# A change to a kernel

A Trainium2 kernel in raw Bass. Each change is traced through the code before it is run; then its result is given, and at the end why.

## The inputs

From the reference program:

~~~python
kernel_name = 'mk_decoder_preln_d1_seqx_r4_597c94'
~~~

The reference program's inputs, by name, type and shape:

~~~text
x: float32 [16, 256, 256]
ctx_1024: float32 [16, 256, 256]
mask_BxS2_bf0: bool [16, 256]
L0_attn_W_qk: float32 [256, 256]
L0_attn_W_v: float32 [256, 256]
L0_attn_alibi_slope: float32 [1]
L0_xattn_wq: float32 [256, 256]
L0_xattn_wk: float32 [256, 256]
L0_xattn_wv: float32 [256, 256]
L0_xattn_wfc: float32 [256, 256]
L0_ffn_w_gate: float32 [256, 8]
L0_ffn_w_gate_up: float32 [8, 256, 2048]
L0_ffn_w_down: float32 [8, 1024, 256]
~~~

## The kernel

This version passes the check below. Parts that the changes do not touch are left out, as marked.

~~~python
from contextlib import ExitStack
import numpy as np
import concourse.bass as bass
from concourse import mybir
F32 = mybir.dt.float32
F16 = mybir.dt.float16
U32 = mybir.dt.uint32
I32 = mybir.dt.int32
U8 = mybir.dt.uint8
ALU = mybir.AluOpType
ACT = mybir.ActivationFunctionType
AX = mybir.AxisListType
B, S, D = 16, 256, 256
P = 128
NT = S // P
NC = D // P
# ... lines 17 to 26 left out
SLOT = 128
STREAMS = 4
# ... lines 29 to 53 left out
def decoder_layer(nc, x, ctx_t_in, mask, mask_t_in, w_qk, w_v, slope, wq, wk, wv, wfc, w_gate, w_gu, w_down, out):
    with ExitStack() as stack:
# ... lines 56 to 123 left out
        count = sb("count", [1, E])
# ... lines 125 to 212 left out
        xn3_h = ab("xn3_h", [P, 2, NT, 2 * D], F16)
        xn3_t = ab("xn3_t", [P, NT, 2 * NC, P], F16)
# ... lines 215 to 219 left out
        rows = sb("rows", [P, STREAMS, 2 * D], F16)
        GAP = 2720
        sb("under_wfc", [P, GAP], U8)
        rows_t = sb("rows_t", [P, STREAMS, 2 * NC, SLOT], F16)
# ... lines 224 to 258 left out
        rows_set = sem("rows_set")
# ... lines 260 to 277 left out
        xn3_hi, xn3_lo, xn3t_in, gate_ps, gate_step, logits_sb, gexp_sb = map(
            sem, "xn3_hi xn3_lo xn3t_in gate_ps gate_step logits_sb gexp_sb".split())
# ... lines 280 to 286 left out
        rows_in, wgu_in, wd_in = sems("rows_in", STREAMS), sems("wgu_in", STREAMS), sems("wd_in", STREAMS)
        second_in = sems("second_in", 3)
        rows_t_in = sems("rows_t_in", STREAMS)
        gu_ps, silu_sb, act_sb = map(sem, "gu_ps silu_sb act_sb".split())
        ahi_sb, alo_sb, down_ps, y0_sb, y1_sb, act_used = map(sem, "ahi_sb alo_sb down_ps y0_sb y1_sb act_used".split())
        zeroed, pads_out, stream_out, k_zeroed, ones_set = map(sem, "zeroed pads_out stream_out k_zeroed ones_set".split())
        act_passed, vec_passed, pool_passed, sp_passed = map(sem, "act_passed vec_passed pool_passed sp_passed".split())
        block = stack.enter_context(nc.Block())
        CONST_LOADS = 2
        ROW_SETS = 2 * 3 + 1
        LN_STEPS = 2
        GATE_STEPS = 13
        PLACE_STEPS = 3
        def attention_loop(eng, first_fronts, iteration):
            first_fronts()
            iteration(0, 0, 0, False, True, True, True, True)
            with eng.Fori(0, 5) as i:
                iteration(2 * i + 1, 1, i, True, True, True, True, True)
                iteration(2 * i + 2, 0, i + 1, True, True, True, True, True)
            iteration(11, 1, 5, True, True, True, True, True)
            iteration(12, 0, 6, True, True, True, True, True)
            iteration(13, 1, 6, True, True, True, True, False)
        @block.sync
        def _(sp):
            def load_x(b, p):
                sp.dma_start(x_in[:, p], x[b].rearrange("(t p) d -> p t d", p=P)).then_inc(x_loaded[p], 16)
            def load_ctx(b, p):
                sp.dma_start(ctx_in[:, p], ctx_t_in[b].rearrange("(c p) q -> p c q", p=P)).then_inc(ctx_loaded[p], 16)
            def load_weight(i, w):
                sp.dma_start(w_raw[:, i], w.rearrange("(c p) n -> p c n", p=P)).then_inc(raw_loaded[i], 16)
            load_x(0, 0)
            load_weight(WQK, w_qk)
            load_ctx(0, 0)
            load_weight(WK, wk)
            load_weight(WV1, w_v)
            sp.dma_start(slope_sb[:], slope.rearrange("(a n) -> a n", a=1).to_broadcast([P, 1])
                         ).then_inc(slope_loaded, 16)
            load_x(1, 1)
            load_weight(WQ, wq)
            load_ctx(1, 1)
            load_weight(WV2, wv)
            sp.dma_start(mask_u8[:], mask).then_inc(consts_loaded, 16)
            sp.dma_start(mask_t8[:], mask_t_in.rearrange("(t p) b -> p t b", p=P)).then_inc(consts_loaded, 16)
            sp.dma_start(wg_sb[:], w_gate.rearrange("(c p) n -> p c n", p=P)).then_inc(gate_loaded, 16)
            load_weight(WFC, wfc)
            def store_stream(c):
                sp.wait_ge(x2_sb, c + 1)
                sp.dma_start(out[bass.ds(c * S, S)].rearrange("(t p) d -> p t d", p=P),
                             x_res[:, bass.ds(c * NT, NT)]).then_inc(stream_out, 16)
            def store_normed(c, p):
# ... lines 337 to 349 stand in the diff
                for i in range(CHUNKS):
                    q = p * CHUNKS + i
                    if q < GU_CHUNKS:
                        src = w_gu[bass.ds(k, 1), q // 2 * P:(q // 2 + 1) * P, q % 2 * CHUNK:(q % 2 + 1) * CHUNK
                                   ].rearrange("e p n -> p (e n)")
                        sp.dma_start(w_piece[:, p, i], src).then_inc(piece_in[p], 16)
                    else:
                        r = (q - GU_CHUNKS) * 4
                        src = w_down[bass.ds(k, 1), r * P:(r + 4) * P].rearrange("e (c p) n -> p (e c) n", p=P)
                        sp.dma_start(w_piece[:, p, i].rearrange("p (c n) -> p c n", c=4), src).then_inc(piece_in[p], 16)
            def store_pieces(b, k, p):
                sp.wait_ge(piece_split, CHUNKS * b + CHUNKS)
                for i in range(CHUNKS):
                    q = p * CHUNKS + i
                    if q < GU_CHUNKS:
                        to = gu_split[bass.ds(k, 1), :, :, q * CHUNK:(q + 1) * CHUNK]
                    else:
                        to = down_split[bass.ds(k, 1), :, :, (q - GU_CHUNKS) * CHUNK:(q - GU_CHUNKS + 1) * CHUNK]
                    sp.dma_start(to.rearrange("e p a n -> p (e a) n"), w_halves[:, i]).then_inc(piece_out, 16)
            load_pieces(0, 0, 0)
            sp.wait_ge(q_zeroed, 1)
            for p in range(2):
                sp.wait_ge(k_zeroed, p + 1)
                sp.dma_start(q_stack[MASK_ROW:MASK_ROW + 1, p], row_const[0:HJ, 0]).then_inc(rows_set, 16)
                for r in range(2):
                    sp.dma_start(k_stack[MAX_ROW + r:MAX_ROW + r + 1, p, r], row_const[0:HJ, 1]).then_inc(rows_set, 16)
            sp.wait_ge(mask_rows_set, 1)
            sp.dma_start(mask_rows, mask_h[:]).then_inc(rows_set, 16)
            for p in range(2):
                sp.sem_inc(normed_out[p], 16)
            sp.sem_inc(xn3t_in, 32)
            sp.wait_ge(zeroed, 1)
            sp.dma_start(normed[B * S:B * S + SLOT], xn3_h[:, 1, 0]).then_inc(pads_out, 16)
            sp.dma_start(out[B * S:B * S + SLOT], xn3_h[:, 1, 0].bitcast(F32)).then_inc(pads_out, 16)
            sp.wait_ge(rows_set, 16 * ROW_SETS)
            def stack_rows(n, p):
                if not isinstance(n, int) or n >= 2:
                    sp.wait_ge(st_ps, 16 * n - 16)
                sp.dma_start(q_stack[MAX_ROW:MAX_ROW + 2, p], row_const[:, 2]).then_inc(q_stacked[p], 16)
                sp.dma_start(k_stack[MASK_ROW:MASK_ROW + 1, p], mask_rows[bass.ds(n, 1)].to_broadcast([H, S])
                             ).then_inc(k_stacked[p], 16)
            def k_rows(half, at, p):
                for r in range(2):
                    o = at + HD * r
                    sp.dma_start(k_stack[o:o + HD, p, r], half[64 * r:64 * r + 64].rearrange("p c q -> p (c q)")
                                 ).then_inc(k_stacked[p], 16)
            def q_rows(half, at, p):
                sp.dma_start(q_stack[at:at + Q_ROWS, p], half[:].rearrange("p c q -> p (c q)")).then_inc(q_stacked[p], 16)
            def stack_k_hi(n, p):
                sp.wait_ge(khi_sb, n + 1)
                k_rows(k_hi, 0, p)
                k_rows(k_hi, Q_ROWS, p)
            def stack_k_lo(n, p):
                sp.wait_ge(klo_sb, n + 1)
                k_rows(k_lo, 2 * Q_ROWS, p)
            def stack_q_hi(n, p):
                sp.wait_ge(qhi_sb, n + 1)
                q_rows(q_hi, 0, p)
                q_rows(q_hi, 2 * Q_ROWS, p)
            def stack_q_lo(n, p):
                sp.wait_ge(qlo_sb, n + 1)
                q_rows(q_lo, Q_ROWS, p)
            def stack_max(s, p):
                sp.wait_ge(nmt_sb, s + 1)
                sp.dma_start(q_stack[MAX_ROW:MAX_ROW + 2, p], nmax_t[:]).then_inc(max_stacked[p], 16)
            def load_next(n, p):
                sp.wait_ge(x1_sb, n - 1)
                sp.wait_ge(ctxt_sb, n - 1)
                load_x(n, p)
                load_ctx(n, p)
            def load_gate_up(e, j, cond=None):
                sp.dma_start(wgu_sb[j][:], gu_split[bass.ds(e, 1)].rearrange("e p a n -> p (e a) n"), cond=cond
                             ).then_inc(wgu_in[j], 16)
            def load_down(e, j, cond=None):
                sp.dma_start(wd_sb[j][:], down_split[bass.ds(e, 1)].rearrange("e p a n -> p (e a) n"), cond=cond
                             ).then_inc(wd_in[j], 16)
            def iteration(b, p, h, c, t, s, f, n):
                if n:
# ... lines 428 to 434 stand in the diff
                    store_pieces(b + 2, h + 1, p)
                    stack_rows(b + 2, p)
                    stack_k_hi(b + 2, p)
                if s and f:
                    stack_max(b + 1, 1 - p)
                if f:
                    stack_k_lo(b + 2, p)
                    stack_q_hi(b + 2, p)
                    stack_q_lo(b + 2, p)
                if c:
                    store_normed(b - 1, 1 - p)
            def first_fronts():
                stack_rows(0, 0)
                stack_k_hi(0, 0)
                stack_k_lo(0, 0)
                load_next(2, 0)
                load_pieces(1, 0, 1)
                stack_rows(1, 1)
                stack_k_hi(1, 1)
                store_pieces(0, 0, 0)
                stack_q_hi(0, 0)
                stack_q_lo(0, 0)
                stack_k_lo(1, 1)
                load_next(3, 1)
                load_pieces(2, 1, 0)
                store_pieces(1, 0, 1)
                stack_max(0, 0)
                stack_q_hi(1, 1)
                stack_q_lo(1, 1)
            attention_loop(sp, first_fronts, iteration)
            def entries_at(s, j):
                row = sp.value_load(slot_tab[0:1, 0, bass.ds(s, 1)], min_val=0, max_val=DUMMY)
                sp.dma_start(slot_entry[:, bass.ds(s, 1)], entries[bass.ds(row, SLOT)].rearrange("(t p) w -> p t w", p=P)
                             ).then_inc(entry_in[j], 16)
            def half_entries_at(s, j):
                for h in range(2):
                    row = sp.value_load(half_tab[0:1, 0, s - FULL, h:h + 1], min_val=0, max_val=DUMMY)
                    sp.dma_start(slot_entry[HALF * h:HALF * h + HALF, s:s + 1],
                                 entries[bass.ds(row, HALF)].rearrange("(t p) w -> p t w", p=HALF)
                                 ).then_inc(entry_in[j], 16)
                sp.dma_start(entry_b[:, s - FULL:s - FULL + 1],
                             entries[bass.ds(row, HALF)].rearrange("(t p) w -> p t w", p=HALF)
                             ).then_inc(entry_in[j], 16)
            def expert(s):
                if isinstance(s, int) and s >= FULL:
                    return sp.value_load(half_tab[0:1, 1, s - FULL, 0:1], min_val=0, max_val=E - 1)
                return sp.value_load(slot_tab[0:1, 1, bass.ds(s, 1)], min_val=0, max_val=E - 1)
            def other(s):
                if isinstance(s, int) and s >= FULL:
                    return sp.value_load(half_tab[0:1, 2, s - FULL, 0:1], min_val=0, max_val=1)
                return sp.value_load(slot_tab[0:1, 2, bass.ds(s, 1)], min_val=0, max_val=1)
            def load_second(m):
                e, i = sp.value_load(half_tab[0:1, 1, m, 1:2], min_val=0, max_val=E - 1), second_of(m)
                if m >= 3:
                    sp.wait_ge(gu_ps, FP * (FULL + m - 3) + FP)
                sp.dma_start(wgu_b[i], gu_split[bass.ds(e, 1)].rearrange("e p a n -> p (e a) n")).then_inc(second_in[i], 16)
                if m >= 3:
                    sp.wait_ge(down_ps, FULL + m - 3 + 1)
                sp.dma_start(wd_b[i], down_split[bass.ds(e, 1)].rearrange("e p a n -> p (e a) n")).then_inc(second_in[i], 16)
            def transpose_rows(j, g):
                sp.wait_ge(rows_in[j], 16 * g + 16)
                sp.sem_inc(sp_passed, 1)
                sp.dma_start_transpose(rows_t[:, j], rows[:, j]).then_inc(rows_t_in[j], 16)
            sp.wait_ge(table_sb, 1)
            sp.wait_ge(scattered[1], 64 * (EARLY_TOKENS // 2) + 16)
            sp.wait_ge(scattered[0], 64 * (EARLY_TOKENS - EARLY_TOKENS // 2))
            for j in range(STREAMS):
                entries_at(j, j)
            sp.wait_ge(piece_out, 16 * CHUNKS * B)
            first = expert(0)
            load_gate_up(first, 0)
            iteration(14, 0, 7, True, True, True, False, False)
            sp.wait_ge(row_sb, STREAMS)
            for j in range(STREAMS):
                entries_at(STREAMS + j, j)
            sp.wait_ge(max_stacked[1], 16 * (B // 2))
            load_down(first, 0)
            sp.wait_ge(exp_sb, 16 * (B - 1))
            transpose_rows(0, 0)
            transpose_rows(1, 0)
            def load_stream(j):
                e = expert(j)
                load_gate_up(e, j)
                load_down(e, j)
            load_stream(1)
            iteration(15, 1, 7, True, True, False, False, False)
            sp.wait_ge(x1_sb, B)
            sp.wait_ge(xn2t_lo, B)
            sp.wait_ge(ctxt_lo, B)
            sp.wait_ge(v2_ps, B)
            sp.wait_ge(qlo_sb, B)
            for p in range(2):
                sp.wait_ge(k_stacked[p], 16 * K_STACKS * (B // 2))
                sp.wait_ge(q_stacked[p], 16 * Q_STACKS * (B // 2))
            load_stream(2)
            transpose_rows(2, 0)
            transpose_rows(3, 0)
            load_stream(3)
            def slot(s, j, g, weights, ahead):
                if weights:
                    e, new = expert(s + STREAMS), other(s + STREAMS)
                    sp.wait_ge(gu_ps, FP * s + FP)
                    transpose_rows(j, g + 1)
                    load_gate_up(e, j, new)
                    sp.wait_ge(down_ps, s + 1)
                    load_down(e, j, new)
                if ahead:
                    sp.wait_ge(row_sb, s + STREAMS + 1)
                    if isinstance(s, int) and s + 2 * STREAMS >= FULL:
                        half_entries_at(s + 2 * STREAMS, j)
                    else:
                        entries_at(s + 2 * STREAMS, j)
# ... lines 547 to 553 stand in the diff
            for p in range(2):
                sp.wait_ge(scattered[p], 64 * (B // 2) + (16 if p == 1 else 0))
            def slots(g0, g1):
                with sp.Fori(g0, g1) as g:
                    for j in range(STREAMS):
                        slot(STREAMS * g + j, j, g, True, True)
            slots(2, 5)
            sp.wait_ge(table_sb, 3)
            sp.wait_ge(stream_out, 16 * B)
            load_second(0)
            slots(5, 8)
            load_second(1)
            slots(8, 11)
            load_second(2)
            slots(11, GROUPS - 3)
            for s in range(FULL - 2 * STREAMS, FULL):
                slot(s, s % STREAMS, s // STREAMS, True, s + STREAMS < FULL)
            load_second(3)
        @block.gpsimd
        def _(pool):
            pool.sem_inc(entry_free, 1)
            pool.sem_inc(xn3_lo, 1)
            def rsqrt_norm1(n):
                pool.wait_ge(ln1_var, n + 1)
                nc.gpsimd.tensor_tensor(rstd[:, 0], var_eps[:, 0], half_neg[:], ALU.pow).then_inc(ln1_rstd, 1)
            def f_norm1(n, p):
                pool.wait_ge(ln1_rstd, n + 1)
                if not isinstance(n, int) or n > 0:
                    pool.wait_ge(xnt_ps, n)
                pool.sem_inc(pool_passed, 1)
                for t in range(NT):
                    o = nc.gpsimd.tensor_scalar(xn[:, t], x_in[:, p, t], moments[:, 0, t, 0:1], rstd[:, 0, t:t + 1],
                                                ALU.subtract, ALU.mult)
                o.then_inc(ln1_done, 1)
            def rsqrt_norm2(n):
                pool.wait_ge(ln2_var, n + 1)
                nc.gpsimd.tensor_tensor(rstd[:, 1], var_eps[:, 1], half_neg[:], ALU.pow).then_inc(ln2_rstd, 1)
            nc.gpsimd.memset(ident[:], 0.0).then_inc(pool_const, 1)
            nc.gpsimd.memset(tri[:], 1.0).then_inc(pool_const, 1)
            nc.gpsimd.memset(half_neg[:], -0.5).then_inc(pool_const, 1)
            nc.gpsimd.iota(iota_e[:], pattern=[[1, E]], base=0, channel_multiplier=0,
                           allow_small_or_imprecise_dtypes=True).then_inc(pool_const, 1)
            nc.gpsimd.iota(region0[:], pattern=[[REGION, E]], base=0, channel_multiplier=0,
                           allow_small_or_imprecise_dtypes=True).then_inc(pool_const, 1)
            nc.gpsimd.iota(ids[:], pattern=[[S, B], [P, NT], [0, TOPK]], base=0, channel_multiplier=1,
                           allow_small_or_imprecise_dtypes=True).then_inc(pool_const, 1)
            nc.gpsimd.iota(fill_i[:], pattern=[[1, ENTRIES // P]], base=0, channel_multiplier=ENTRIES // P
                           ).then_inc(pool_const, 1)
            early, late = EARLY // STREAMS, (FULL - EARLY) // STREAMS
            for to, stride in ((slot_id, EARLY_STRIDE), (slot_order, early)):
# ... lines 604 to 637 left out
            def scatter_first(c, p, u):
                pool.wait_ge(scattered[1 - p], 64 * u + (FILL if p == 0 else 0))
                pool.sem_inc(entry_free, 1)
                pool.wait_ge(entry_sb, 2 * c + 2)
                pool.wait_ge(pos_sb, c + 1)
                pool.sem_inc(pool_passed, 1)
# ... lines 644 to 659 left out
            def xn3_rest(c, p):
                pool.wait_ge(xn3_hi, c + 1)
                nc.gpsimd.tensor_tensor(xn3_h[:, p, :, D:2 * D], xn3[:], xn3_h[:, p, :, 0:D], ALU.subtract
                                        ).then_inc(xn3_lo, 1)
            def split_lo(k, i):
                pool.wait_ge(piece_hi, CHUNKS * k + i + 1)
                pool.sem_inc(pool_passed, 1)
# ... lines 667 to 734 left out
            def gather(s, j, g):
                known = EARLY_TOKENS * S if isinstance(s, int) and s < EARLY else B * S + SLOT
                pool.wait_ge(row_sb, s + 1)
                if not isinstance(s, int) or s >= STREAMS:
                    pool.wait_ge(rows_t_in[j], 16 * g)
                pool.sem_inc(pool_passed, 1)
                nc.gpsimd.indirect_dma_start(
                    out=rows[:, j], out_offset=None, in_=normed[0:known],
                    in_offset=bass.IndirectOffsetOnAxis(ap=row_i[:, j:j + 1], axis=0)).then_inc(rows_in[j], 16)
# ... lines 744 to 751 left out
            def scatter_results(s, j, g):
# ... lines 753 to 755 left out
                pool.sem_inc(pool_passed, 1)
# ... lines 757 to 834 left out
        def _(act):
# ... lines 836 to 864 left out
                copy(p1_t[:], bank_a(n)[:, 0:3 * P].rearrange("p (b q) -> p b q", b=3)).then_inc(p1t_sb, 1)
            def f_xn2t(n):
                act.wait_ge(xn2t_ps, n + 1)
                nc.scalar.activation(xn2_t[:], as_chunks(bank_a(n)), ACT.Copy, scale=XSCALE)
                nc.scalar.activation(xn2_h[:, HI], as_chunks(bank_a(n)), ACT.Copy, scale=XSCALE).then_inc(xn2t_sb, 1)
            def f_ctxt(n, p, u):
                act.wait_ge(ctx_loaded[p], 16 * u + 16)
                if not isinstance(n, int) or n > 0:
                    act.wait_ge(v2_ps, n)
                nc.scalar.activation(ctx_t[:], ctx_in[:, p], ACT.Copy, scale=XSCALE)
                nc.scalar.activation(ctx_h[:, HI], ctx_in[:, p], ACT.Copy, scale=XSCALE).then_inc(ctxt_sb, 1)
            def f_q(n, q, u):
                act.wait_ge(q_ps, n + 1)
                if not isinstance(n, int) or n > 0:
                    act.wait_ge(q_stacked[q], 16 * Q_STACKS * u)
                nc.scalar.activation(q_hi[:], as_chunks(bank_b(n)), ACT.Copy, scale=HSCALE * UNSCALE).then_inc(qhi_sb, 1)
            def f_k(n, q, u):
                act.wait_ge(k_ps, n + 1)
                if not isinstance(n, int) or n > 0:
                    act.wait_ge(k_stacked[q], 16 * K_STACKS * u)
                nc.scalar.activation(k_hi[:], as_chunks(bank_b(n)), ACT.Copy, scale=UNSCALE).then_inc(khi_sb, 1)
            def f_v2(n, p):
                act.wait_ge(v2_ps, n + 1)
                if not isinstance(n, int) or n >= 2:
                    act.wait_ge(pv_ps, 8 * n - 8)
                nc.scalar.activation(v_aug[:, p, :, :, 0:HD], bank_v(n)[:].rearrange("p (t h d) -> p t h d", t=NT, h=H),
                                     ACT.Copy, scale=UNSCALE).then_inc(v2_sb, 1)
            def h_max(s):
                act.wait_ge(nmt_ps, s + 1)
                nc.scalar.activation(nmax_t[:], s_ring[0][0:H, 0:S], ACT.Copy, scale=MAX_Q).then_inc(nmt_sb, 1)
            def h_exp(b, g, r):
                act.wait_ge(st_ps, 16 * b + 2 * g + r + 1)
                if r == 0 and (not isinstance(b, int) or b > 0 or g >= 2):
                    act.wait_ge(pv_ps, 8 * b + g - 1)
                elif r == 0 and g == 0:
                    act.wait_ge(mask_set, 1)
                act.sem_inc(act_passed, 1)
                nc.scalar.activation(probs_t[:, g % 2, r], t_ring[r][:].rearrange("p (j q) -> p j q", j=2),
                                     ACT.Exp, bias=mask_bias[:, g % 2, bass.ds(b, 1)]).then_inc(exp_sb, 1)
            def h_out(b, p, jp):
                act.wait_ge(pv_ps, 8 * b + 2 * jp + 2)
                copy(o_t[:, p, jp], pv[:, 0:S]).then_inc(o_sb, 1)
            def t_ont(c):
                act.wait_ge(ont_ps, c + 1)
                nc.scalar.activation(o_nt[:], as_chunks(tail), ACT.Copy, scale=XSCALE)
                nc.scalar.activation(o_nh[:, HI], as_chunks(tail), ACT.Copy, scale=XSCALE).then_inc(ont_sb, 1)
            def t_xn3(c, p, u):
                act.wait_ge(ln3_done, c + 1)
                act.wait_ge(normed_out[p], 16 * u + 16)
# ... lines 914 to 919 stand in the diff
            def split_hi(k, i, p, u):
                act.wait_ge(piece_in[p], 16 * CHUNKS * u)
                if isinstance(k, int) and k == 0:
                    act.wait_ge(w_lo, 2 * i + 2)
                elif i == 0:
                    act.wait_ge(piece_split, CHUNKS * k)
                    act.wait_ge(piece_out, 16 * CHUNKS * k)
                nc.scalar.activation(w_halves[:, i, 0], w_piece[:, p, i], ACT.Copy, scale=WSCALE)
                nc.scalar.activation(w_scaled[:, i], w_piece[:, p, i], ACT.Copy, scale=WSCALE).then_inc(piece_hi, 1)
            def iteration(b, p, h, c, t, s, f, n):
                if f:
                    f_xnt(b + 2)
                    f_ctxt(b + 2, p, h + 1)
                    split_hi(b + 2, 0, p, h + 2)
                    f_q1(b + 2)
                if c:
                    t_ont(b - 1)
                if f:
                    f_k(b + 2, 1 - p, h + p + 1)
                if t:
                    h_exp(b, 0, 0)
                    h_exp(b, 0, 1)
                if f:
                    split_hi(b + 2, 1, p, h + 2)
                if t:
                    h_exp(b, 1, 0)
                    h_exp(b, 1, 1)
                if f:
                    f_probs(b + 2)
                    f_v1(b + 2)
                if t:
                    h_exp(b, 2, 0)
                    h_exp(b, 2, 1)
                if f:
                    f_probs_t(b + 2)
                if t:
                    h_exp(b, 3, 0)
# ... lines 957 to 962 stand in the diff
                    split_hi(b + 2, 2, p, h + 2)
                if t:
                    h_exp(b, 4, 0)
                    h_exp(b, 4, 1)
                    h_out(b, p, 1)
                    h_exp(b, 5, 0)
                    h_exp(b, 5, 1)
                    h_exp(b, 6, 0)
                    h_exp(b, 6, 1)
                    h_out(b, p, 2)
                if c:
                    t_gate(b - 1)
                if f:
                    f_xn2t(b + 2)
                if t:
                    h_exp(b, 7, 0)
                    h_exp(b, 7, 1)
                    h_out(b, p, 3)
                if f:
                    f_v2(b + 2, p)
                if s:
                    h_max(b + 1)
                if f:
                    f_q(b + 2, 1 - p, h + p + 1)
            def before_last():
                b, p, h = B - 2, 0, B // 2 - 1
                h_exp(b, 0, 0)
                t_ont(b - 1)
                h_exp(b, 0, 1)
                h_exp(b, 1, 0)
                h_exp(b, 1, 1)
                h_exp(b, 2, 0)
                h_exp(b, 2, 1)
                h_out(b, p, 0)
                h_exp(b, 3, 0)
                h_exp(b, 3, 1)
                h_exp(b, 4, 0)
                h_exp(b, 4, 1)
                h_out(b, p, 1)
                h_exp(b, 5, 0)
                h_exp(b, 5, 1)
# ... lines 1004 to 1009 stand in the diff
                t_gate(b - 1)
                h_out(b, p, 3)
                h_max(b + 1)
            def gate_hi():
                act.wait_ge(gate_loaded, 16)
                nc.scalar.activation(wg_split[:, HI], wg_sb[:], ACT.Copy, scale=PSCALE).then_inc(w_hi, 1)
            def pads_ready():
                act.wait_ge(pads_out, 32)
            def first_fronts():
                f_ctxt(0, 0, 0)
                weight_hi(1)
                f_xnt(0)
                weight_hi(2)
                weight_hi(3)
                weight_hi(4)
                f_q1(0)
                f_k(0, 1, 0)
                weight_hi(5)
                gate_hi()
                f_xnt(1)
                f_probs(0)
                f_v1(0)
                f_v2(0, 0)
                f_probs_t(0)
                f_ctxt(1, 1, 0)
                split_hi(0, 0, 0, 1)
                split_hi(0, 1, 0, 1)
                f_q1(1)
                split_hi(0, 2, 0, 1)
                f_k(1, 0, 1)
                f_xn2t(0)
                f_probs(1)
                f_v1(1)
                f_probs_t(1)
                f_q(0, 1, 0)
                f_v2(1, 1)
                split_hi(1, 0, 1, 1)
                split_hi(1, 1, 1, 1)
                split_hi(1, 2, 1, 1)
                f_xn2t(1)
                pads_ready()
                f_q(1, 0, 1)
                h_max(0)
            attention_loop(act, first_fronts, iteration)
            def act_round(s, f):
                act.wait_ge(act_sb, FP * s + f + 1)
                if not isinstance(s, int) or s > 0:
                    if f < FP - 1:
                        act.wait_ge(act_used, (FP - 1) * (s - 1) + f + 1)
                    else:
                        act.wait_ge(down_ps, s)
                copy(act_hi[:, f], act_t[:, f % 2]).then_inc(ahi_sb, 1)
            def result(s, j):
                act.wait_ge(down_ps, s + 1)
                act.wait_ge(place_sb, s + 1)
                if not isinstance(s, int) or s >= STREAMS:
                    act.wait_ge(y_out, 16 * (s - STREAMS + 1))
                nc.scalar.activation(y_sb[:, j], down_banks[j % 2][:, 0:D], ACT.Copy, scale=slot_gate[:, j:j + 1]
                                     ).then_inc(y0_sb, 1)
            def last_tail(s, f):
                if s == 1 and f == 2:
# ... lines 1071 to 1076 stand in the diff
                first = isinstance(s, int) and s == 0
                for f in range(FP):
                    act.wait_ge(gu_ps, FP * s + f + 1)
                    if not first or f >= 2:
                        act.wait_ge(act_sb, FP * s + f - 1)
                    nc.scalar.activation(silu_g[:, f % 2], gu_ring[f][:, 0:2 * SLOT], ACT.Silu,
                                         scale=1 / (WSCALE * RSCALE)).then_inc(silu_sb, 1)
                    if f >= 1:
                        act_round(s, f - 1)
                    if f == 2 and j % 2 == 1:
                        result(s - 1, j - 1)
                    if isinstance(s, int):
                        last_tail(s, f)
                act_round(s, FP - 1)
            before_last()
            act.wait_ge(nmt_sb, B)
            nc.scalar.dma_start(q_stack[MAX_ROW:MAX_ROW + 2, 1], nmax_t[:]).then_inc(max_stacked[1], 16)
            def last_attention():
                b = B - 1
                for g in range(HJ):
                    h_exp(b, g, 0)
                    h_exp(b, g, 1)
                    if g == 1:
                        t_ont(b - 1)
                    if g in (2, 4, 6):
# ... lines 1102 to 1107 stand in the diff
            last_attention()
            for s in range(2 * STREAMS):
                slot(s, s % STREAMS)
            with act.Fori(2, GROUPS - 1) as g:
                for j in range(STREAMS):
                    slot(STREAMS * g + j, j)
            for s in range(FULL, NSLOT):
                slot(s, s % STREAMS)
        @block.vector
        def _(vec):
            def stats_of(src, st, step):
                vec.sem_inc(vec_passed, 1)
                for t in range(NT):
                    o = nc.vector.bn_stats(st[:, t], src[:, t])
                o.then_inc(step, 1)
            def aggregate(k, st, mo, step):
                vec.wait_ge(step, LN_STEPS * k + 1)
                vec.sem_inc(vec_passed, 1)
                for t in range(NT):
                    o = nc.vector.bn_aggr(mo[:, t], st[:, t])
                o.then_inc(step, 1)
            def variance(k, mo, ve, step, var):
                vec.wait_ge(step, LN_STEPS * k + 2)
                nc.vector.tensor_scalar(ve, mo[:, :, 1], EPS_LN, None, ALU.add).then_inc(var, 1)
            def normalise(src, dst, k, mo, rs, rst, done):
                vec.wait_ge(rst, k + 1)
                for t in range(NT):
                    o = nc.vector.tensor_scalar(dst[:, t], src[:, t], mo[:, t, 0:1], rs[:, t:t + 1],
                                                ALU.subtract, ALU.mult)
                o.then_inc(done, 1)
            def residual(m):
                return x_res[:, bass.ds(m * NT, NT)]
            def f_stats1(n, p, u):
                vec.wait_ge(x_loaded[p], 16 * u + 16)
                if not isinstance(n, int) or n > 0:
                    vec.wait_ge(ln1_done, n)
                stats_of(x_in[:, p], stats, ln1_step)
            def f_aggr1(n):
                aggregate(n, stats, moments[:, 0], ln1_step)
            def f_var1(n):
                variance(n, moments[:, 0], var_eps[:, 0], ln1_step, ln1_var)
            def f_scores(n):
                vec.wait_ge(sc_ps, n + 1)
                if isinstance(n, int) and n == 0:
                    vec.wait_ge(alibi_masked, 2)
                nc.vector.scalar_tensor_tensor(s1[:], bank_a(n)[:, 0:P + S], SCALE / XSCALE, alibi[:], ALU.mult, ALU.add
                                               ).then_inc(s1_step, 1)
            def f_row_max(n):
                vec.wait_ge(s1_step, n + 1)
                nc.vector.tensor_reduce(nmax1[:, 0:1], s1[:, 0:P], AX.X, ALU.max, negate=True)
                nc.vector.tensor_reduce(nmax1[:, 1:2], s1[:, P:P + S], AX.X, ALU.max, negate=True
                                        ).then_inc(nmax1_sb, 1)
            def f_sums(n):
                vec.wait_ge(p1_sb, n + 1)
                nc.vector.reciprocal(rsum1[:], sum1[:]).then_inc(rsum1_sb, 1)
            def f_attn(n, p):
                vec.wait_ge(at_ps, n + 1)
                vec.wait_ge(rsum1_sb, n + 1)
                for t in range(NT):
                    o = nc.vector.scalar_tensor_tensor(
# ... lines 1168 to 1198 left out
            def t_divide(c, qt, bank_):
                if qt == 0:
                    vec.wait_ge(xn3_lo, c + 1)
# ... lines 1202 to 1231 left out
            def t_norm3(c):
                vec.wait_ge(xn3_lo, c + 1)
# ... lines 1234 to 1236 left out
            def t_gate_max(c):
                vec.wait_ge(gate_ps, c + 2)
# ... lines 1239 to 1256 left out
            def t_top(c):
                vec.wait_ge(gate_step, GATE_STEPS * c + 4)
                vec.sem_inc(vec_passed, 1)
                for t in range(NT):
                    nc.vector.max(top_v[:, t], gprob[:, t]).then_inc(gate_step, 1)
            def t_top_index(c):
                vec.wait_ge(gate_step, GATE_STEPS * c + 6)
                vec.sem_inc(vec_passed, 1)
# ... lines 1265 to 1295 left out
            def t_rows(c, p):
                vec.wait_ge(entry_free, c + 1)
                vec.sem_inc(vec_passed, 1)
# ... lines 1299 to 1433 left out
            nc.vector.memset(xn3_h[:, 1, 0], 0.0).then_inc(zeroed, 1)
# ... lines 1435 to 1632 left out
            def slot_rows(s, j, g):
                vec.wait_ge(entry_in[j], 16 * g + (48 if isinstance(s, int) and s >= FULL else 16))
                vec.sem_inc(vec_passed, 1)
                nc.vector.tensor_copy(row_i[:, j:j + 1], slot_entry[:, bass.ds(s, 1), ROW]).then_inc(row_sb, 1)
            def slot_places(s, j):
                if not isinstance(s, int) or s >= STREAMS:
                    vec.wait_ge(y_out, 16 * (s - STREAMS + 1))
                vec.sem_inc(vec_passed, 1)
# ... lines 1641 to 1670 left out
            def slot(s, j, g, more):
                first = isinstance(s, int) and s == 0
                for f in range(FP):
                    vec.wait_ge(silu_sb, FP * s + f + 1)
                    if not first or f >= 2:
                        vec.wait_ge(alo_sb, FP * s + f - 1)
                    nc.vector.scalar_tensor_tensor(act_t[:, f % 2], gu_ring[f][:, 2 * SLOT:4 * SLOT],
                                                   ASCALE / (WSCALE * RSCALE), silu_g[:, f % 2], ALU.mult, ALU.mult
                                                   ).then_inc(act_sb, 1)
                    if f >= 1:
                        act_rest(s, f - 1)
                    if f == 2 and j % 2 == 0 and not first:
                        result(s - 1, (j - 1) % STREAMS)
                    if isinstance(s, int):
                        last_tail(s, f)
                    if f == 3:
                        slot_places(s, j)
                        if more:
                            slot_rows(s + STREAMS, j, g + 1)
                act_rest(s, FP - 1)
# ... lines 1691 to 1716 left out
            for s in range(2 * STREAMS):
                slot(s, s % STREAMS, s // STREAMS, True)
            with vec.Fori(2, GROUPS - 2) as g:
                for j in range(STREAMS):
                    slot(STREAMS * g + j, j, g, True)
            for s in range(FULL - STREAMS, NSLOT):
                slot(s, s % STREAMS, s // STREAMS, s < FULL)
            result(NSLOT - 1, (NSLOT - 1) % STREAMS)
        @block.tensor
        def _(pe):
# ... lines 1727 to 1748 left out
            pe.sem_inc(gate_ps, 1)
# ... lines 1750 to 1901 left out
            def t_gate(c):
                pe.wait_ge(xn3t_in, 16 * c + 48)
                products = [(r, w, k) for r, w in ((HI, HI), (LO, HI), (HI, LO)) for k in range(NC)]
                for t in range(NT):
                    for i, (r, w, k) in enumerate(products):
                        o = nc.tensor.matmul(tail[:, t * E:(t + 1) * E], xn3_t[:, t, NC * r + k], wg_split[:, w, k],
                                             start=(i == 0), stop=(i == len(products) - 1))
                o.then_inc(gate_ps, 1)
# ... lines 1910 to 2101 left out
            def gate_up(s, j, f):
# ... lines 2103 to 2114 left out
                for part in range(4):
                    half, tile_ = part // 2, 2 * f + part % 2
                    if mixed:
                        for h, w_ in enumerate((wgu_sb[j], wgu_b[second_of(s - FULL)])):
                            to = part * SLOT + h * HALF
                            for i, (c, w, r) in enumerate(products):
                                at = c * 2 * F + half * F + tile_ * P
                                o = nc.tensor.matmul(gu_ring[f][:, to:to + HALF], w_[:, w, at:at + P],
                                                     rows_t[:, j, NC * r + c, h * HALF:h * HALF + HALF], start=(i == 0),
                                                     stop=(i == len(products) - 1))
                        continue
                    for i, (c, w, r) in enumerate(products):
                        at = c * 2 * F + half * F + tile_ * P
                        o = nc.tensor.matmul(gu_ring[f][:, part * SLOT:(part + 1) * SLOT], wgu_sb[j][:, w, at:at + P],
                                             rows_t[:, j, NC * r + c], start=(i == 0), stop=(i == len(products) - 1))
# ... lines 2130 to 2174 left out
            def slot(s, j, g):
                if not isinstance(s, int) or s > 0:
                    pe.wait_ge(rows_t_in[j], 16 * g + 16)
                    pe.wait_ge(wgu_in[j], 16 * g + 16)
                for f in range(FP):
                    if not isinstance(s, int) or s > 0 or f > 1:
                        gate_up(s, j, f)
                    if isinstance(s, int):
                        last_tail(s, f)
                    if f >= 2:
                        down(s, j, g, f - 2)
                    elif not isinstance(s, int) or s > 0:
                        down(s - 1, (j - 1) % STREAMS, g - (0 if j else 1), FP - 2 + f)
            before_last()
            def last_attention():
# ... lines 2190 to 2194 left out
                for g in range(HJ):
# ... lines 2196 to 2205 left out
                    if g == 4:
                        pe.wait_ge(rows_t_in[0], 16)
# ... lines 2208 to 2215 left out
            for s in range(2 * STREAMS):
                slot(s, s % STREAMS, s // STREAMS)
            with pe.Fori(2, GROUPS - 1) as g:
                for j in range(STREAMS):
                    slot(STREAMS * g + j, j, g)
            for s in range(FULL, NSLOT):
                slot(s, s % STREAMS, s // STREAMS)
# ... lines 2223 to 2242 left out
~~~

## The check

Each version is built for the chip and then run in the instruction-level simulator with its race detector on. The run must end, and the outputs must be finite and agree with the reference within bounds. A version can fail by a data race, a semaphore race, a deadlock, NaN or inf, wrong values, a read of memory that it has not written, or a refusal by the build. The simulator fills memory that was never written with NaN and refuses most reads of bytes that still belong to an earlier tile. The race detector takes semaphore waits and drains, with what follows from them, as order. Queue order serves between TensorE's matmuls and transposes, except in the row-tile case below; on another engine it does not order a compute instruction's write after an earlier compute instruction's read, whatever the distance. It also counts as data races, when nothing orders them, two engines on one PSUM bank and 32-partition quadrant, reads included; two matmuls from different row tiles of one tiling mode into one bank and quadrant; and two Pool instructions in which different Q7 cores both read or both write the same 16 partitions, the cores being counted from each operand's start partition. A wait on an engine's compute instruction covers its earlier compute instructions. Most reads of SBUF or PSUM bytes last written under another tensor's name are refused, padding included.

## Change 1, to the kernel above

~~~diff
--- before.py
+++ after.py
@@ -337,13 +337,6 @@
                 sp.wait_ge(xn3_lo, c + 2)
                 sp.dma_start(normed[bass.ds(c * S, S)].rearrange("(t p) d -> p t d", p=P), xn3_h[:, p]
                              ).then_inc(normed_out[p], 16)
-            def transpose_normed(c, p):
-                sp.wait_ge(xn3_lo, c + 2)
-                sp.sem_inc(sp_passed, 1)
-                sp.wait_ge(gate_ps, c + 1)
-                sp.sem_inc(sp_passed, 1)
-                sp.dma_start_transpose(xn3_t[:].rearrange("p t a n -> p (t a) n"),
-                                       xn3_h[:, p].rearrange("p t d -> p (t d)")).then_inc(xn3t_in, 16)
             def load_pieces(b, k, p):
                 if not isinstance(b, int) or b >= 2:
                     sp.wait_ge(piece_hi, CHUNKS * (b - 1))
@@ -428,7 +421,6 @@
                     load_pieces(b + 3, h + 1 + p, 1 - p)
                 if c:
                     store_stream(b - 1)
-                    transpose_normed(b - 1, 1 - p)
                 if f and (not isinstance(b, int) or b + 4 < B):
                     load_next(b + 4, p)
                 if f:
@@ -547,7 +539,6 @@
             for s in range(2 * STREAMS):
                 if s == 2:
                     store_stream(B - 1)
-                    transpose_normed(B - 1, 1)
                     store_normed(B - 1, 1)
                 slot(s, s % STREAMS, s // STREAMS, True, True)
             sp.wait_ge(table_sb, 2)
@@ -914,6 +905,13 @@
                 act.wait_ge(xn3t_in, 16 * c + 16)
                 act.sem_inc(act_passed, 1)
                 copy(xn3_h[:, p, :, 0:D], xn3[:]).then_inc(xn3_hi, 1)
+            def t_turn(c, p):
+                act.wait_ge(xn3_lo, c + 2)
+                act.sem_inc(act_passed, 1)
+                act.wait_ge(gate_ps, c + 1)
+                act.sem_inc(act_passed, 1)
+                nc.scalar.dma_start_transpose(xn3_t[:].rearrange("p t a n -> p (t a) n"),
+                                              xn3_h[:, p].rearrange("p t d -> p (t d)")).then_inc(xn3t_in, 16)
             def t_gate(c):
                 act.wait_ge(logits_sb, c + 1)
                 nc.scalar.activation(gexp[:], logits[:], ACT.Exp, scale=1 / (RSCALE * PSCALE)).then_inc(gexp_sb, 1)
@@ -957,6 +955,7 @@
                     h_exp(b, 3, 1)
                 if c:
                     t_xn3(b - 1, 1 - p, h + p - 1)
+                    t_turn(b - 1, 1 - p)
                 if t:
                     h_out(b, p, 0)
                 if f:
@@ -1004,6 +1003,7 @@
                 t_xn3(b - 1, 1, b // 2 - 1)
                 h_exp(b, 6, 0)
                 h_exp(b, 6, 1)
+                t_turn(b - 1, 1)
                 h_out(b, p, 2)
                 h_exp(b, 7, 0)
                 h_exp(b, 7, 1)
@@ -1071,6 +1071,8 @@
                     t_ont(B - 1)
                 if s == 3 and f == 0:
                     t_xn3(B - 1, 1, B // 2 - 1)
+                if s == 3 and f == 2:
+                    t_turn(B - 1, 1)
                 if s == 4 and f == 3:
                     t_gate(B - 1)
             def slot(s, j):
@@ -1102,6 +1104,8 @@
                         h_out(b, 1, g // 2 - 1)
                     if g == 5:
                         t_xn3(b - 1, 0, b // 2)
+                    if g == 6:
+                        t_turn(b - 1, 0)
                     if g == 7:
                         t_gate(b - 1)
                 h_out(b, 1, 3)
~~~

### Trace

1. Hunks in order.
- SP loses `transpose_normed`: waits `xn3_lo`, `gate_ps`, a transpose of `xn3_h[:, p]` into `xn3_t`, and `xn3t_in` += 16.
- SP `iteration` loses its call for `b - 1`.
- SP slot 2 loses its call for `B - 1`.
- ACT gains `t_turn(c, p)` with the same waits, operands and semaphore.
- ACT `iteration` calls it right after `t_xn3(b - 1, ...)`.
- `before_last` calls it after `h_exp(b, 6, 1)`.
- `last_tail` calls it at slot 3, f 2.
- `last_attention` calls it at g 6.

2. Coverage. ACT `iteration` runs with `c` true for b = 1..13, which gives c = 0..12 with parity `1 - p`: b = 1 has p = 1, so c = 0 uses half 0. `before_last` has b = 14 and turns 13 with parity 1. `last_attention` has b = 15 and turns 14 with parity 0. Slot 3 turns 15 with parity 1. All sixteen turns happen once, each after its `t_xn3`, and all parities agree.

3. Values of `xn3t_in`. SP still does `sp.sem_inc(xn3t_in, 32)`, and turn c takes it from 32+16c to 48+16c. PE `t_gate(c)` waits `16 * c + 48`, exactly turn c complete. ACT `t_xn3(c)` waits `16 * c + 16`, which for c = 2 is 48 (turn 0 complete), for c = 7 is 128 (turn 5) and for c = 15 is 256 (turn 13). Those are the last turns that read the same half of `xn3_h`.

4. Can increments from two sources now mix? Previously all came from SP. ACT executes `t_xn3(0)` first, with its wait for 16, and before turn 0 is issued only SP's 32 can meet it. So turn 0's increment is ordered after SP's. Can turns c-1 and c be in flight together? Turn c waits `gate_ps` >= c+1. PE adds 1 at the start, so that value means `t_gate(c-1)` is done, and that gate waited 16c+32, the end of turn c-1. The increments are strictly sequential, so no wait is ambiguous.

5. Data order of the transpose. It reads `xn3_h[:, p]`, whose high part ACT wrote and whose low part Pool wrote. The wait `xn3_lo` >= c+2, with Pool's initial 1, means `xn3_rest(c)` is done; that one waited `xn3_hi` >= c+1, so both writes are covered. It writes `xn3_t`, read by PE in `t_gate(c-1)`, and `gate_ps` closes this. The next overwrite of the half waits as in step 3. Pool's low write of c+2 waits for `xn3_hi` and inherits that order.

6. Is the operand legal? ACT issues through the hardware descriptor generator, and the Trainium skill's DMA page allows a transpose from SP or ACT. The data is F16 and the destination is SBUF with 128 partitions.

7. Waits lost on SP. `store_normed(c)` carries its own `xn3_lo` >= c+2. `store_stream` carries `x2_sb`. `load_next`, `load_pieces`, `store_pieces` and the stack helpers have their own waits. Only `gate_ps` >= c+1 disappears outright. What could lean on it? Streamed weights may overlay attention buffers, and that layout is left out. Before `load_stream(2)` SP names `x1_sb`, `xn2t_lo`, `ctxt_lo`, `v2_ps`, `qlo_sb` and the stack semaphores. Before `load_second(0)` it waits `table_sb` >= 3 and both `scattered` totals. The totals suggest routing of token block 15, but the link from gate 15 lies in omitted lines. No printed line needs the lost wait.

8. Deadlock on `gate_ps`. ACT's previous `t_gate(c-1)` waited `logits_sb` >= c. That should follow PE's gate c-1 through `t_gate_max`, although the increment is unprinted. Turn 0 needs 1, which PE supplies at the start. Turn 14 at g 6 follows `t_gate(13)` in `before_last`, and turn 15 at slot 3 follows `t_gate(14)` at g 7. Since a consumer of each gate has already run on ACT, this wait should hold nothing up.

9. Deadlock on `xn3_lo`. ACT now stalls until Pool has run `xn3_rest(c)`. In `iteration` the stall sits directly before `h_out(b, p, 0)` and `split_hi(b + 2, 2, ...)`. If Pool ran its third `split_lo(b + 2, 2)` ahead of `xn3_rest(b - 1)`, it would wait for a `piece_hi` that ACT gives only after the turn, and both would stop. Pool's iteration order is left out, so this stays an open risk. ACT's own order puts `t_xn3` before the third split, so a mirrored Pool order is free of the cycle.

10. The same question at slot 3, f 2. ACT has done `t_xn3(15)` at f 0, and `result(2, 2)` precedes `last_tail` in the body. Pool would block if it asked for slot 3's result first, which needs slot 4's `silu_sb`. SP's `store_normed(15, 1)` sits before its slot 2 and already needs `xn3_rest(15)`, so Pool must reach it before the gather for slot 10, which waits `rows_t_in[2]` >= 32. That bounds Pool's order but does not settle it.

11. PE and SP against the stalls. SP's `stack_max` waits `nmt_sb` from the end of ACT's iteration, but turn c does not wait for `store_normed` of the same c. Turn c waits only on Pool and PE, so no cycle runs through SP directly. At g 6, `h_exp(6, ...)` needs PE past `pe.wait_ge(rows_t_in[0], 16)` at g 4; SP issues that transpose after `exp_sb` >= 240, which `before_last` completes.

12. Two transposing streams. `transpose_rows` stays on SP, and turns 14 and 15 are now on ACT. Row transpose 0 is finished before turn 14 by step 11. Rows 1, 2 and 3 around turn 14, and `transpose_rows(j, 1)` around turn 15, have no mutual wait. The skill's DMA page says transposes from SP and ACT in flight together can silently corrupt both destinations on silicon. They touch disjoint bytes (`rows`/`rows_t` against `xn3_h`/`xn3_t`), and the race rules of the check name memory, banks, tiles and Pool cores, not crossbar streams. It is a real chip hazard, but the stated check gives no rule that meets it.

13. Weighing. Every access and count of the moved transpose closes on printed lines. Three risks remain: Pool's unseen order (deadlock), an overlay that used the lost `gate_ps` wait, and the unserialised transpose streams if the simulator models them. The riskiest new access is turn 0's write and increment on ACT, closed by `act.wait_ge(xn3t_in, 16 * c + 16)` and `act.wait_ge(gate_ps, c + 1)`. The forecast is a pass.

Verdict before the run: it passes the check (chance of passing: 66 in 100).

### Result

The version failed with a data race.

~~~text
RaceCondition: Serialization hazard (transpose DMA then transpose DMA): the earlier instruction completes at semaphore $234 >= 16 and engine Activation has only waited for $234 >= 0 when the current instruction issues; two descriptor streams (different issuing engines or SWDGE queues) may have crossbar transposes in flight at the same time. On trn2 both complete with status ok while whole source rows can land in the wrong columns of both destinations. Make that engine wait for the value the earlier instruction completes at, its full completion count: a smaller count, or waiting only until the earlier instruction has issued, is not enough.
Earlier instruction:
I-620 :  SP DmaTransposeAnt out=[dt.float16@rows_t_set+512:[[2048, 128], [128, 4], [1, 128]]] in=[dt.float16@rows_set+512:[[2048, 128], [1, 512]]] tile_src_rows=16 tile_src_cols=128  update:S[rows_t_in1]+=16
Current instruction:
I-5308 : ACT DmaTransposeAnt out=[dt.float16@xn3_t_set:[[1024, 128], [128, 8], [1, 128]]] in=[dt.float16@xn3_h_set:[[2048, 128], [1, 1024]]] tile_src_rows=16 tile_src_cols=128  update:S[xn3t_in]+=16
~~~

## Trying a fix

Step 12 found it. I-620 is `transpose_rows(1, 0)`, complete at `rows_t_in1` >= 16; I-5308 fits turn 14 at g 6, Activation having waited for 0. The SP/ACT order needs completion waits both ways, for turn 15 too; the former SP order is safest.

~~~diff
--- before.py
+++ after.py
@@ -520,4 +520,5 @@
                 sp.wait_ge(q_stacked[p], 16 * Q_STACKS * (B // 2))
             load_stream(2)
+            sp.wait_ge(xn3t_in, 16 * B + 16)
             transpose_rows(2, 0)
             transpose_rows(3, 0)
@@ -541,4 +542,5 @@
                     store_stream(B - 1)
                     store_normed(B - 1, 1)
+                    sp.wait_ge(xn3t_in, 16 * B + 32)
                 slot(s, s % STREAMS, s // STREAMS, True, True)
             sp.wait_ge(table_sb, 2)
@@ -1073,4 +1075,6 @@
                     t_xn3(B - 1, 1, B // 2 - 1)
                 if s == 3 and f == 2:
+                    for j in range(2):
+                        act.wait_ge(rows_t_in[j], 32)
                     t_turn(B - 1, 1)
                 if s == 4 and f == 3:
@@ -1106,4 +1110,6 @@
                         t_xn3(b - 1, 0, b // 2)
                     if g == 6:
+                        for j in range(2):
+                            act.wait_ge(rows_t_in[j], 16)
                         t_turn(b - 1, 0)
                     if g == 7:
~~~

Rows 0 and 1 finish before turn 14, which ends at 272 before row 2; their second transposes finish before turn 15, which ends at 288 before row 2's second. Turn 13 precedes row 0 through `max_stacked[1]`. Later increments follow the counted ones. The SP order is the one that ran before, so a deadlock is unlikely; Pool's left-out order and an overlay that leaned on the lost `gate_ps` wait remain the main risks. Chance of passing: 82 in 100.

The patched version passed the check.

The run confirms that no crossbar hazard is left between the two streams; it was made in the simulator, not on a chip. The patch cures the fault by completion waits in both directions. It gives up overlap: SP holds row 2's transposes until turns 14 and 15 are complete. The wait for `rows_t_in[0]` >= 16 is likely spare, and no run tested the four hunks alone. Issuing every transpose from ACT is another place to mend. That turn 13 precedes row 0 through `max_stacked[1]` rests partly on the unprinted increment of `logits_sb`.

## Why change 1 failed

The rule that decides is the crossbar's: of two transposing streams, the later must wait for the earlier one's full completion count, whatever bytes they touch. It comes from the message and from the Trainium skill's DMA page. Before the change both kinds of transpose were issued from SP, so they formed one stream and needed no wait between them. A trn2 chip is exposed too; it can corrupt both destinations silently.

The trace in hindsight. Step 12 went wrong. It found that rows 1, 2 and 3 and turn 14 "have no mutual wait" and recalled the silent corruption, then closed with "the stated check gives no rule that meets it". It assumed that the check covers only overlapping bytes, banks and Pool cores, though the skill states this ordering as a correctness rule. Step 13 repeated the doubt ("if the simulator models them") and forecast a pass.

The recount of `xn3t_in` in step 3 holds (48, 128, 256). The deadlock risks of steps 9 and 10 and the lost `gate_ps` wait of step 7 stand in the patched version, which ran to its end with right values in the simulator. Turn 15 against `transpose_rows(j, 1)` is likely a second crossing of the same kind; no message names it, and the patched version orders it as well.

To carry over. When a change moves a DMA transpose to another issuing engine, list every transpose on the other streams (the old engine, and any GpSimd gather with transpose, included). Between any two of different streams that can overlap, require that the later one waits for the full completion count of the earlier one, even where their bytes are disjoint.
